# DLRM tower: embedding gathers, pairwise field interactions and a top network

A Trainium2 kernel in raw Bass, and a series of changes to it. Each change is traced through the code, then its result is given.

The kernel handles 2048 rows as 8 rounds of two 128-row tiles, each tile in four quarters of seven chunks plus one "left" use. The sync queue loads ids, constants and context and stores `y`; the GpSimd queue gathers 39 embedding fields per tile into `x_rows`. The vector queue turns each tile, splits it into three bfloat16 parts together with the scalar queue, and multiplies `left` by the selected operand into a four-slot `product` ring. The tensor queue selects operands into two alternating `selected_ps` tensors, sums products in `hidden_ps` and runs transposes, grams and the top network through two `aux_ps` banks, which the scalar queue empties. Counting semaphores order work across the queues; the waited values come from round and tile numbers and from `Count` objects that the vector, scalar and tensor queues advance in step.

## The inputs

The reference program's inputs, by name, type and shape:

~~~text
dense_ctx: float32 [2048, 16]
ids: int32 [2048, 39]
tbl_0: float32 [1000, 32]
tbl_1: float32 [12500, 32]
tbl_2: float32 [1250, 32]
tbl_3: float32 [1250, 32]
tbl_4: float32 [1000, 32]
tbl_5: float32 [12500, 32]
tbl_6: float32 [1250, 32]
tbl_7: float32 [125000, 32]
tbl_8: float32 [1000, 32]
tbl_9: float32 [1000, 32]
tbl_10: float32 [125000, 32]
tbl_11: float32 [12500, 32]
tbl_12: float32 [125000, 32]
tbl_13: float32 [1250, 32]
tbl_14: float32 [125000, 32]
tbl_15: float32 [1250, 32]
tbl_16: float32 [1000, 32]
tbl_17: float32 [125000, 32]
tbl_18: float32 [1000, 32]
tbl_19: float32 [12500, 32]
tbl_20: float32 [1000, 32]
tbl_21: float32 [1250, 32]
tbl_22: float32 [12500, 32]
tbl_23: float32 [1250, 32]
tbl_24: float32 [1250, 32]
tbl_25: float32 [1250, 32]
tbl_26: float32 [125000, 32]
tbl_27: float32 [1250, 32]
tbl_28: float32 [1250, 32]
tbl_29: float32 [125000, 32]
tbl_30: float32 [1000, 32]
tbl_31: float32 [1000, 32]
tbl_32: float32 [1250, 32]
tbl_33: float32 [12500, 32]
tbl_34: float32 [1250, 32]
tbl_35: float32 [1000, 32]
tbl_36: float32 [1000, 32]
tbl_37: float32 [1000, 32]
tbl_38: float32 [1000, 32]
W_top1: float32 [208, 512]
b_top1: float32 [512]
W_top2: float32 [512, 256]
b_top2: float32 [256]
W_top3: float32 [256, 1]
L0_rec_W1: float32 [1521, 128]
L0_rec_W2: float32 [2496, 128]
~~~

## The kernel

This version passes the check below.

~~~python
from contextlib import ExitStack
import concourse.bass as bass
from concourse import mybir
F32 = mybir.dt.float32
BF16 = mybir.dt.bfloat16
I32 = mybir.dt.int32
ALU = mybir.AluOpType
ACT = mybir.ActivationFunctionType
FIELDS = 39
DIM = 32
BATCH = 2048
TILE = 128
GROUPS = 4
BLOCKS = TILE // GROUPS
ROUNDS = BATCH // (2 * TILE)
QUARTERS = 4
QCOLS = TILE * DIM // QUARTERS
QBLOCKS = BLOCKS // QUARTERS
HALF = QCOLS // 2
HID = 64
FIN2 = 128
COPIES = 3
ROWS = COPIES * FIELDS
SHIFTS = (FIELDS + 1) // 2
CHUNKS = -(-SHIFTS // COPIES)
LAST_ROWS = (SHIFTS - COPIES * (CHUNKS - 1)) * FIELDS
HALF_F = (FIELDS + 1) // 2
PADDED = 2 * HALF_F
GCOLS = 2 * GROUPS * HALF_F
GRAM_BATCHES = (3, 3, 2)
RING = 4
TOP1, TOP2, CTX = 512, 256, 16
M1, M2 = TOP1 // 128, TOP2 // 128
PAIR = 2 * TILE
A_AT = 5
USES = CHUNKS + 1
SPREAD_AT = {False: {0: (0, 1), 1: (2,), 2: (3,), 3: (4,)}, True: {0: (0, 1, 2, 3, 4)}}
AUX_ROUND = 2 * (QUARTERS + QUARTERS * (1 + len(GRAM_BATCHES))) + 6
AUX_END = 1 + len(GRAM_BATCHES) + 6
Y_COPY = 2 * (1 + len(GRAM_BATCHES)) + 6
Y_LAST = AUX_END - QUARTERS
class Count:
    def __init__(self, start, n=0):
        self.start, self.n = start, n
    def next(self):
        self.n += 1
        return self.n
    def value(self, n=None):
        return self.start + (self.n if n is None else n)
def aux_start(i):
    return i * AUX_ROUND - (AUX_END - QUARTERS)
def product_rows(chunk):
    return LAST_ROWS if chunk == CHUNKS - 1 else ROWS
def uses_of_quarter():
    return [*range(A_AT), "left", *range(A_AT, CHUNKS)]
def dlrm_tower(nc, dense_t, ids, tables, w1_pairs, w1_mirrored, w1_final, w2_pairs,
               w_top1, b_top1, w_top2, b_top2, w_top3, selection, ident, y):
    ctx = ExitStack()
    with ctx:
        def sb(name, shape, dt=F32):
            return ctx.enter_context(nc.sbuf_tensor(name, shape, dt))
        def pb(name, shape, dt=F32):
            return ctx.enter_context(nc.psum_tensor(name, shape, dt))
        def sem(name):
            return ctx.enter_context(nc.semaphore(name))
        w_pair = sb("w_pair", [ROWS, CHUNKS, HID])
        w_mirror = sb("w_mirror", [ROWS, CHUNKS, HID])
        w_final = sb("w_final", [128, HALF_F, HID])
        w_second = sb("w_second", [128, HALF_F, FIN2])
        wt1_z1 = sb("wt1_z1", [128, TOP1])
        wt1_z2 = sb("wt1_z2", [128, TOP1])
        wt1_ctx = sb("wt1_ctx", [CTX, TOP1])
        wt2 = sb("wt2", [128, M1, TOP2])
        wt3 = sb("wt3", [128, M2])
        bias1 = sb("bias1", [128, M1])
        bias2 = sb("bias2", [128, M2])
        select = sb("select", [ROWS, 1 + CHUNKS, 128], BF16)
        eye_bf = sb("eye_bf", [128, 128], BF16)
        eye_f = sb("eye_f", [128, 128])
        ids_sb = [sb(f"ids_sb{p}", [TILE, FIELDS], I32) for p in range(2)]
        x_rows = [sb(f"x_rows{p}", [TILE, FIELDS * DIM]) for p in range(2)]
        x_gd = [sb(f"x_gd{p}", [128, PADDED, BLOCKS]) for p in range(2)]
        x_rest = sb("x_rest", [128, BLOCKS, FIELDS])
        x_parts = sb("x_parts", [128, BLOCKS, COPIES, FIELDS], BF16)
        x_cols = [sb(f"x_cols{p}", [ROWS, QUARTERS, QCOLS], BF16) for p in range(2)]
        left = [sb(f"left{q}", [ROWS, QCOLS]) for q in range(2)]
        product = [sb(f"product{r}", [ROWS, QCOLS]) for r in range(RING)]
        hidden = [sb(f"hidden{q}", [128, HALF]) for q in range(2)]
        hx = sb("hx", [128, BLOCKS, 2 * HID])
        x_diag = sb("x_diag", [128, BLOCKS, 2, GROUPS, HALF_F])
        gram_h = sb("gram_h", [128, HALF_F, PAIR])
        gram_x = sb("gram_x", [128, HALF_F, PAIR])
        z1 = sb("z1", [128, PAIR])
        z2 = sb("z2", [128, PAIR])
        ctx_t = sb("ctx_t", [CTX, PAIR])
        top1 = sb("top1", [128, M1, PAIR])
        top2 = sb("top2", [128, M2, PAIR])
        y_sb = sb("y_sb", [1, PAIR])
        selected_ps = [pb(f"selected_ps{s}", [128, QCOLS]) for s in range(2)]
        hidden_ps = [pb(f"hidden_ps{q}", [128, HALF]) for q in range(2)]
        aux_ps = [pb(f"aux_ps{n}", [128, HALF]) for n in range(2)]
        gathers_begun = sem("gathers_begun")
        consts = sem("consts_loaded")
        casts = sem("casts_loaded")
        ids_loaded = [sem(f"ids_loaded{p}") for p in range(2)]
        gathered = [sem(f"gathered{p}") for p in range(2)]
        ctx_loaded = sem("ctx_loaded")
        cleared = sem("buffers_cleared")
        weights_ready = sem("pair_weights_summed")
        x_turned = sem("x_turned")
        high_ready = sem("high_part_ready")
        rest_ready = sem("rest_ready")
        mid_ready = sem("mid_part_ready")
        parts_ready = sem("x_parts_ready")
        spread = sem("x_spread")
        selected = sem("selected")
        left_copied = sem("left_copied")
        products = sem("products_ready")
        summed = sem("products_summed")
        hidden_copied = sem("hidden_copied")
        aux_ready = sem("aux_ready")
        aux_copied = sem("aux_copied")
        y_free = sem("y_free")
        y_stored = sem("y_stored")
        CONSTS = [
            (w_pair[:], w1_pairs), (w_mirror[:], w1_mirrored), (eye_f[:], ident), (w_final[:], w1_final), (w_second[:], w2_pairs),
            (wt1_z1[0:HID, :], w_top1[0:HID, :]), (wt1_z1[HID:2 * HID, :], w_top1[0:HID, :]),
            (wt1_z2[:], w_top1[HID:HID + FIN2, :]), (wt1_ctx[:], w_top1[HID + FIN2:, :]),
            (wt2[:], w_top2.rearrange("(m p) n -> p m n", p=128)),
            (wt3[:], w_top3), (bias1[:], b_top1), (bias2[:], b_top2),
        ]
        CASTS = [(select[:], selection), (eye_bf[:], ident)]
        block = ctx.enter_context(nc.Block())
        @block.sync
        def _(sp):
            def load_ids(i, p):
                sp.dma_start(ids_sb[p][:], ids[bass.ds((2 * i + p) * TILE, TILE), :])\
                  .then_inc(ids_loaded[p], 16)
            def load_ctx(i):
                sp.dma_start(ctx_t[:], dense_t[:, bass.ds(i * PAIR, PAIR)]).then_inc(ctx_loaded, 16)
            def store_y(i):
                last = isinstance(i, int) and i == ROUNDS
                sp.wait_ge(aux_copied, aux_start(i) + (Y_LAST if last else Y_COPY))
                sp.dma_start(y[:, bass.ds((i - 1) * PAIR, PAIR)], y_sb[:]).then_inc(y_stored, 16)
                sp.wait_ge(y_stored, 16 * i)
                sp.sem_inc(y_free, 1)
            def round_(i):
                for p in range(2):
                    sp.wait_ge(gathered[p], 16 * FIELDS * i)
                    load_ids(i, p)
                store_y(i)
                load_ctx(i)
            for p in range(2):
                load_ids(0, p)
            for dst, src in CONSTS:
                sp.dma_start(dst, src).then_inc(consts, 16)
            load_ctx(0)
            with sp.Fori(1, ROUNDS) as i:
                round_(i)
            store_y(ROUNDS)
        @block.gpsimd
        def _(pool):
            def gather(i, p, first):
                if not first:
                    pool.wait_ge(x_turned, 2 * i + p - 1)
                pool.wait_ge(ids_loaded[p], 16 * (i + 1))
                pool.sem_inc(gathers_begun, 1)
                for f in range(FIELDS):
                    pool.indirect_dma_start(
                        out=x_rows[p][:, f * DIM:(f + 1) * DIM], out_offset=None,
                        in_=tables[f], in_offset=bass.IndirectOffsetOnAxis(ap=ids_sb[p][:, f:f + 1], axis=0),
                    ).then_inc(gathered[p], 16)
            for dst, src in CASTS:
                pool.dma_start(dst, src).then_inc(casts, 16)
            for p in range(2):
                gather(0, p, True)
            with pool.Fori(1, ROUNDS) as i:
                for p in range(2):
                    gather(i, p, False)
        @block.vector
        def _(dve):
            def turn(i, p):
                dve.wait_ge(gathered[p], 16 * FIELDS * (i + 1))
                nc.vector.transpose(x_gd[p][:, 0:FIELDS, :].rearrange("p f l -> p (f l)"),
                                    x_rows[p][:]).then_inc(x_turned, 1)
            def rest(t, p):
                dve.wait_ge(high_ready, t + 1)
                nc.vector.tensor_tensor(x_rest[:], x_gd[p][:, 0:FIELDS, :].rearrange("p f l -> p l f"),
                                        x_parts[:, :, 0, :], ALU.subtract).then_inc(rest_ready, 1)
            def low(t):
                dve.wait_ge(mid_ready, t + 1)
                nc.vector.tensor_tensor(x_parts[:, :, 2, :], x_rest[:], x_parts[:, :, 1, :],
                                        ALU.subtract).then_inc(parts_ready, 1)
            def round_(i, first=False, last=False):
                sel = Count(2 * QUARTERS * USES * i + 1)
                prod = Count(2 * QUARTERS * CHUNKS * i)
                lefts = Count(2 * QUARTERS * i)
                for p in range(2):
                    more = not (last and p == 1)
                    i_next, p_next = (i, 1) if p == 0 else (i + 1, 0)
                    t_next = 2 * i + p + 1
                    for q in range(QUARTERS):
                        lefts.next()
                        for use in uses_of_quarter():
                            sel.next()
                            if use == "left":
                                continue
                            n = prod.next()
                            rows = product_rows(use)
                            if use == 0:
                                dve.wait_ge(left_copied, lefts.value())
                            skipped = int(not more and q == QUARTERS - 1 and use >= A_AT)
                            dve.wait_ge(selected, sel.value() - skipped)
                            if not first or n > RING:
                                dve.wait_ge(summed, prod.value() - RING)
                            nc.vector.tensor_tensor(
                                product[(n - 1) % RING][0:rows, :], left[q % 2][0:rows, :],
                                selected_ps[sel.n % 2][0:rows, :], ALU.mult).then_inc(products, 1)
                            if more and (q, use) == (0, 0):
                                if not (first and p == 0):
                                    dve.wait_ge(spread, t_next - 1)
                                turn(i_next, p_next)
                            if more and (q, use) == (0, 4):
                                rest(t_next, p_next)
                            if more and (q, use) == (1, 1):
                                low(t_next)
            for p in range(2):
                nc.vector.memset(x_gd[p][:, FIELDS:PADDED, :], 0.0).then_inc(cleared, 1)
            nc.vector.memset(hx[:, :, HID + FIELDS:2 * HID], 0.0).then_inc(cleared, 1)
            nc.vector.memset(x_diag[:].rearrange("p l a g f -> p (l a g f)"), 0.0).then_inc(cleared, 1)
            nc.vector.memset(y_sb[:], 0.0).then_inc(y_free, 1)
            dve.wait_ge(consts, 16 * len(CONSTS))
            nc.vector.tensor_tensor(w_pair[:], w_pair[:], w_mirror[:], ALU.add).then_inc(weights_ready, 1)
            turn(0, 0)
            rest(0, 0)
            low(0)
            round_(0, first=True)
            with dve.Fori(1, ROUNDS - 1) as i:
                round_(i)
            round_(ROUNDS - 1, last=True)
        @block.scalar
        def _(act):
            def copy(out, in_):
                return nc.scalar.activation(out, in_, ACT.Copy)
            def high(t, p):
                act.wait_ge(x_turned, t + 1)
                copy(x_parts[:, :, 0, :], x_gd[p][:, 0:FIELDS, :].rearrange("p f l -> p l f"))\
                    .then_inc(high_ready, 1)
            def mid(t):
                act.wait_ge(rest_ready, t + 1)
                copy(x_parts[:, :, 1, :], x_rest[:]).then_inc(mid_ready, 1)
            def spread_x(p, part):
                if part == 0:
                    copy(hx[:, :, HID:HID + FIELDS], x_gd[p][:, 0:FIELDS, :].rearrange("p f l -> p l f"))
                    return
                rows = slice(DIM * (part - 1), DIM * part)
                last = copy(x_diag[rows, :, :, part - 1, :],
                            x_gd[p][rows, :, :].rearrange("p (f a) l -> p l a f", a=2))
                if part == GROUPS:
                    last.then_inc(spread, 1)
            def take_left(sel, q, ahead=1):
                act.wait_ge(selected, sel.value(sel.n + ahead))
                copy(left[q % 2][:], selected_ps[(sel.n + ahead) % 2][0:ROWS, :]).then_inc(left_copied, 1)
            def take_hidden(n_summed, q):
                act.wait_ge(summed, n_summed)
                copy(hidden[q % 2][:], hidden_ps[q % 2][:]).then_inc(hidden_copied, 1)
            def aux(counts, work):
                n = counts.next()
                act.wait_ge(aux_ready, counts.value())
                work(aux_ps[(n - 1) % 2]).then_inc(aux_copied, 1)
            def x_turn(counts, p, q):
                aux(counts, lambda bank: copy(x_cols[p][:, q, :], bank[:].bitcast(BF16)[0:ROWS, :]))
            def hidden_turn(counts, q):
                out = hx[:, q * QBLOCKS:(q + 1) * QBLOCKS, 0:HID].rearrange("p (c m) k -> p m c k", c=2)
                aux(counts, lambda bank: copy(out, bank[:].rearrange("p (m c k) -> p m c k", c=2, k=HID)))
            def grams(counts, p, q, b):
                n = GRAM_BATCHES[b]
                l0 = q * QBLOCKS + sum(GRAM_BATCHES[:b])
                def work(bank):
                    view = bank[:, 0:n * GCOLS].rearrange("p (l a g f) -> p a l g f", a=2, g=GROUPS, f=HALF_F)
                    for to, rows in ((gram_h, 0), (gram_x, HID)):
                        cols = to[:, :, TILE * p:TILE * (p + 1)].rearrange("p f (g l) -> p l g f", g=GROUPS)
                        for a in range(2):
                            last = copy(cols[HID * a:HID * (a + 1), l0:l0 + n, :, :],
                                        view[rows:rows + HID, a, :, :, :])
                    return last
                aux(counts, work)
            def round_end(counts, step, i):
                def relu(out, bank, m0, bias, ms):
                    for k in range(ms):
                        last = nc.scalar.activation(out[:, m0 + k, :], bank[:, k * PAIR:(k + 1) * PAIR],
                                                    ACT.Relu, bias=bias[:, m0 + k:m0 + k + 1])
                    return last
                if step == "z":
                    aux(counts, lambda bank: copy(z2[:], bank[:, 0:PAIR]))
                    aux(counts, lambda bank: copy(z1[:], bank[:, 0:PAIR]))
                elif step == "top1":
                    aux(counts, lambda bank: relu(top1, bank, 0, bias1, 2))
                    aux(counts, lambda bank: relu(top1, bank, 2, bias1, 2))
                elif step == "top2":
                    aux(counts, lambda bank: relu(top2, bank, 0, bias2, 2))
                else:
                    act.wait_ge(y_free, i)
                    aux(counts, lambda bank: copy(y_sb[:], bank[0:1, 0:PAIR]))
            def quarter_end(counts, p, q):
                hidden_turn(counts, q)
                for b in range(len(GRAM_BATCHES)):
                    grams(counts, p, q, b)
            def round_(i, first=False, last=False):
                sel = Count(2 * QUARTERS * USES * i + 1)
                prod = Count(2 * QUARTERS * CHUNKS * i)
                aux_n = Count(QUARTERS if first else aux_start(i))
                for p in range(2):
                    more = not (last and p == 1)
                    i_next, p_next = (i, 1) if p == 0 else (i + 1, 0)
                    t = 2 * i + p
                    for q in range(QUARTERS):
                        before = (p, q - 1) if q else (1 - p, QUARTERS - 1)
                        has_before = not (first and (p, q) == (0, 0))
                        end_of_round = not first and (p, q) == (0, 1)
                        for pos, use in enumerate(uses_of_quarter()):
                            sel.next()
                            if pos == 0:
                                if has_before:
                                    take_hidden(prod.value(), before[1])
                            if q == 1:
                                for part in SPREAD_AT[end_of_round].get(pos, ()):
                                    spread_x(p, part)
                            if pos == 0 and end_of_round:
                                round_end(aux_n, "z", i)
                            if pos == 1 and q >= 2 and more:
                                x_turn(aux_n, p_next, 2 * (q - 2))
                            if pos == 2 and q >= 2 and more:
                                x_turn(aux_n, p_next, 2 * (q - 2) + 1)
                            if pos == 2 and q == 0 and more:
                                high(t + 1, p_next)
                            if pos == 3:
                                if has_before:
                                    hidden_turn(aux_n, before[1])
                                if end_of_round:
                                    round_end(aux_n, "top1", i)
                            if pos == 4 and (more or q < QUARTERS - 1):
                                take_left(sel, q + 1)
                            if pos == 4 and has_before:
                                grams(aux_n, *before, 0)
                            if pos == 6:
                                if has_before:
                                    grams(aux_n, *before, 1)
                                if end_of_round:
                                    round_end(aux_n, "top2", i)
                            if pos == 7:
                                if q == 0 and more:
                                    mid(t + 1)
                                if has_before:
                                    grams(aux_n, *before, 2)
                                if end_of_round:
                                    round_end(aux_n, "y", i)
                            if use != "left":
                                prod.next()
                return aux_n
            act.wait_ge(cleared, 4)
            act.wait_ge(consts, 16 * len(CONSTS))
            high(0, 0)
            mid(0)
            aux_n = Count(0)
            for q in range(QUARTERS):
                x_turn(aux_n, 0, q)
                if q == 0:
                    take_left(Count(1), 0, ahead=0)
            round_(0, first=True)
            with act.Fori(1, ROUNDS - 1) as i:
                round_(i)
            aux_n = round_(ROUNDS - 1, last=True)
            take_hidden(2 * QUARTERS * CHUNKS * ROUNDS, QUARTERS - 1)
            quarter_end(aux_n, 1, QUARTERS - 1)
            for step in ("z", "top1", "top2", "y"):
                round_end(aux_n, step, ROUNDS)
        @block.tensor
        def _(pe):
            def aux(counts, work, needs=None):
                n = counts.next()
                least = n - 2 if needs is None else max(n - 2, needs)
                if not isinstance(counts.start, int) or counts.start + least > 0:
                    pe.wait_ge(aux_copied, counts.value(least))
                work(aux_ps[(n - 1) % 2]).then_inc(aux_ready, 1)
                return n
            def x_turn(counts, t, p, q):
                if q == 0:
                    pe.wait_ge(parts_ready, t + 1)
                def work(bank):
                    for m in range(QBLOCKS):
                        last = nc.tensor.transpose(
                            bank[:].bitcast(BF16)[0:ROWS, m * 128:(m + 1) * 128],
                            x_parts[:, q * QBLOCKS + m, :, :].rearrange("p c f -> p (c f)"), eye_bf[:])
                    return last
                aux(counts, work)
            def hidden_turn(counts, n_copied, q):
                pe.wait_ge(hidden_copied, n_copied)
                def work(bank):
                    for m in range(HALF // 128):
                        cols = slice(m * 128, (m + 1) * 128)
                        last = nc.tensor.transpose(bank[:, cols], hidden[q % 2][:, cols], eye_f[:])
                    return last
                return aux(counts, work)
            def grams(counts, turned, n_spread, q, b):
                if b == 0:
                    pe.wait_ge(spread, n_spread)
                l0 = q * QBLOCKS + sum(GRAM_BATCHES[:b])
                def work(bank):
                    for m in range(GRAM_BATCHES[b]):
                        last = nc.tensor.matmul(
                            bank[:, m * GCOLS:(m + 1) * GCOLS], hx[:, l0 + m, :],
                            x_diag[:, l0 + m, :, :, :].rearrange("p a g f -> p (a g f)"),
                            start=True, stop=True)
                    return last
                return aux(counts, work, turned)
            def z_step(counts, needs):
                def second(bank):
                    for f in range(HALF_F):
                        last = nc.tensor.matmul(bank[:, 0:PAIR], w_second[:, f, :], gram_h[:, f, :],
                                                start=f == 0, stop=f == HALF_F - 1)
                    return last
                def first_(bank):
                    for f in range(HALF_F):
                        half = f % 2
                        last = nc.tensor.matmul(bank[HID * half:HID * (half + 1), 0:PAIR],
                                                w_final[:, f, :], gram_x[:, f, :],
                                                start=f < 2, stop=f >= HALF_F - 2)
                    return last
                aux(counts, second, needs)
                return aux(counts, first_, needs)
            def top1_step(counts, needs, i):
                pe.wait_ge(ctx_loaded, 16 * i)
                for h in range(2):
                    def work(bank):
                        for k in range(2):
                            cols = slice((2 * h + k) * 128, (2 * h + k + 1) * 128)
                            out = bank[:, k * PAIR:(k + 1) * PAIR]
                            nc.tensor.matmul(out, wt1_z1[:, cols], z1[:], start=True, stop=False)
                            nc.tensor.matmul(out, wt1_z2[:, cols], z2[:], start=False, stop=False)
                            last = nc.tensor.matmul(out, wt1_ctx[:, cols], ctx_t[:], start=False, stop=True)
                        return last
                    n = aux(counts, work, needs)
                return n
            def top2_step(counts, needs):
                def work(bank):
                    for k in range(M2):
                        out = bank[:, k * PAIR:(k + 1) * PAIR]
                        for m in range(M1):
                            last = nc.tensor.matmul(out, wt2[:, m, k * 128:(k + 1) * 128], top1[:, m, :],
                                                    start=m == 0, stop=m == M1 - 1)
                    return last
                return aux(counts, work, needs)
            def y_step(counts, needs):
                def work(bank):
                    for m in range(M2):
                        last = nc.tensor.matmul(bank[0:1, 0:PAIR], wt3[:, m:m + 1], top2[:, m, :],
                                                start=m == 0, stop=m == M2 - 1)
                    return last
                aux(counts, work, needs)
            def select_into(n_selected, what, p, q):
                chunk = 0 if what == "left" else 1 + what
                for h in range(2):
                    last = nc.tensor.matmul(selected_ps[n_selected % 2][:, h * HALF:(h + 1) * HALF],
                                            select[:, chunk, :], x_cols[p][:, q, h * HALF:(h + 1) * HALF],
                                            start=True, stop=True)
                last.then_inc(selected, 1)
            def sum_products(n, chunk, q):
                rows = product_rows(chunk)
                for c in range(2):
                    last = nc.tensor.matmul(hidden_ps[q % 2][HID * c:HID * (c + 1), :],
                                            w_pair[0:rows, chunk, :],
                                            product[(n - 1) % RING][0:rows, c * HALF:(c + 1) * HALF],
                                            start=chunk == 0, stop=chunk == CHUNKS - 1)
                last.then_inc(summed, 1)
            def round_(i, first=False, last=False):
                sel = Count(2 * QUARTERS * USES * i + 1)
                prod = Count(2 * QUARTERS * CHUNKS * i)
                lefts = Count(2 * QUARTERS * i + 1)
                hid = Count(2 * QUARTERS * i)
                aux_n = Count(QUARTERS if first else aux_start(i))
                order = [(p, q, use) for p in range(2) for q in range(QUARTERS) for use in uses_of_quarter()]
                order += [(2, 0, 0), (2, 0, 1)]
                for n_use, (p, q, use) in enumerate(order[:-2]):
                    pos = n_use % USES
                    more = not (last and p == 1)
                    t = 2 * i + p
                    before = (p, q - 1) if q else (1 - p, QUARTERS - 1)
                    has_before = not (first and (p, q) == (0, 0))
                    end_of_round = not first and (p, q) == (0, 1)
                    if use == "left":
                        lefts.next()
                        if more or q < QUARTERS - 1:
                            pe.wait_ge(left_copied, lefts.value())
                    else:
                        n = prod.next()
                        pe.wait_ge(products, prod.value())
                    p2, q2, use2 = order[n_use + 2]
                    if use2 == "left":
                        q2 += 1
                    p2, q2 = p2 + q2 // QUARTERS, q2 % QUARTERS
                    if not (last and p2 == 2):
                        if (q2, use2) in ((0, "left"), (1, "left"), (2, "left"), (3, "left")):
                            if q2 == 0:
                                pe.wait_ge(aux_copied, aux_n.value(x_turned_n))
                        select_into(sel.n + 2 + 1, use2, p2 % 2, q2)
                    sel.next()
                    if use != "left":
                        if use == 0 and (not first or p or q >= 2):
                            pe.wait_ge(hidden_copied, hid.value() - 1)
                        sum_products(n, use, q)
                    if pos == 0 and end_of_round:
                        z_n = z_step(aux_n, gram_n)
                    if pos in (0, 1) and q >= 2 and more:
                        x_turn(aux_n, t + 1, 1 - p, 2 * (q - 2) + pos)
                        x_turned_n = aux_n.n
                    if pos == 2:
                        if has_before:
                            turned_n = hidden_turn(aux_n, hid.value(), before[1])
                        if end_of_round:
                            top_n = top1_step(aux_n, z_n, i)
                    if has_before and pos in (4, 6, 7):
                        b = (4, 6, 7).index(pos)
                        n_spread = t + 1 if q else t
                        gram_n = grams(aux_n, turned_n, n_spread, before[1], b)
                    if end_of_round and pos == 6:
                        top_n = top2_step(aux_n, top_n)
                    if end_of_round and pos == 7:
                        y_step(aux_n, top_n)
                    if pos == USES - 1:
                        hid.next()
                return aux_n
            pe.wait_ge(consts, 16 * len(CONSTS))
            pe.wait_ge(casts, 16 * len(CASTS))
            pe.wait_ge(cleared, 4)
            pe.wait_ge(weights_ready, 1)
            aux_n = Count(0)
            for q in range(QUARTERS):
                x_turn(aux_n, 0, 0, q)
                if q == 0:
                    pe.wait_ge(aux_copied, 1)
                    select_into(0, "left", 0, 0)
                    select_into(1, 0, 0, 0)
            pe.wait_ge(aux_copied, QUARTERS)
            pe.wait_ge(left_copied, 1)
            select_into(2, 1, 0, 0)
            round_(0, first=True)
            with pe.Fori(1, ROUNDS - 1) as i:
                round_(i)
            aux_n = round_(ROUNDS - 1, last=True)
            turned_n = hidden_turn(aux_n, 2 * QUARTERS * ROUNDS, QUARTERS - 1)
            for b in range(len(GRAM_BATCHES)):
                gram_n = grams(aux_n, turned_n, 2 * ROUNDS, QUARTERS - 1, b)
            z_n = z_step(aux_n, gram_n)
            top_n = top1_step(aux_n, z_n, ROUNDS)
            top_n = top2_step(aux_n, top_n)
            y_step(aux_n, top_n)
def build(nc, a, out):
    dlrm_tower(nc, a["dense_t"], a["ids"], [a[f"tbl_{f}"] for f in range(FIELDS)], a["w1_pairs"],
               a["w1_mirrored"], a["w1_final"], a["w2_pairs"], a["w_top1"], a["b_top1"], a["w_top2"],
               a["b_top2"], a["w_top3"], a["selection"], a["ident"], out)
def lay_out(inputs):
    import numpy as np
    w1 = np.asarray(inputs["L0_rec_W1"]).reshape(FIELDS, FIELDS, 2 * HID)
    w2 = np.asarray(inputs["L0_rec_W2"]).reshape(FIELDS, HID, FIN2)
    i = np.arange(FIELDS)
    pairs = np.zeros((COPIES, FIELDS, CHUNKS, HID), np.float32)
    mirrored = np.zeros((COPIES, FIELDS, CHUNKS, HID), np.float32)
    selection = np.zeros((COPIES, FIELDS, 1 + CHUNKS, 128), np.float32)
    for a in range(COPIES):
        selection[:, i, 0, a * FIELDS + i] = 1.0
        for c in range(CHUNKS):
            shift = COPIES * c + a
            if shift >= SHIFTS:
                continue
            j = (i + shift) % FIELDS
            pairs[a, :, c] = w1[i, j, :HID]
            if shift:
                mirrored[a, :, c] = w1[j, i, :HID]
            selection[:, j, 1 + c, a * FIELDS + i] = 1.0
    final = np.zeros((HALF_F, 2, HID, HID), np.float32)
    second = np.zeros((HALF_F, 2, HID, FIN2), np.float32)
    for f in range(FIELDS):
        final[f // 2, f % 2, :FIELDS] = w1[:, f, HID:]
        second[f // 2, f % 2] = w2[f]
    arrays = {
        "dense_t": np.asarray(inputs["dense_ctx"]).T,
        "ids": np.asarray(inputs["ids"]),
        "w1_pairs": pairs.reshape(ROWS, CHUNKS, HID),
        "w1_mirrored": mirrored.reshape(ROWS, CHUNKS, HID),
        "w1_final": final.transpose(1, 2, 0, 3).reshape(128, HALF_F, HID),
        "w2_pairs": second.transpose(1, 2, 0, 3).reshape(128, HALF_F, FIN2),
        "w_top1": np.asarray(inputs["W_top1"]),
        "b_top1": np.asarray(inputs["b_top1"]).reshape(M1, 128).T,
        "w_top2": np.asarray(inputs["W_top2"]),
        "b_top2": np.asarray(inputs["b_top2"]).reshape(M2, 128).T,
        "w_top3": np.asarray(inputs["W_top3"]).reshape(M2, 128).T,
        "selection": selection.reshape(ROWS, 1 + CHUNKS, 128),
        "ident": np.eye(128, dtype=np.float32),
    }
    for f in range(FIELDS):
        arrays[f"tbl_{f}"] = np.asarray(inputs[f"tbl_{f}"])
    return {k: np.ascontiguousarray(v) for k, v in arrays.items()}
def kernel(**inputs):
    import concourse.bacc as bacc
    from concourse.bass_utils import run_bass_kernel_spmd
    arrays = lay_out(inputs)
    nc = bacc.Bacc("TRN2", target_bir_lowering=False, num_devices=1)
    args = {}
    for name, v in arrays.items():
        args[name] = nc.dram_tensor(f"in_{name}", v.shape, mybir.dt.from_np(v.dtype), kind="ExternalInput").ap()
    out = nc.dram_tensor("y_out", (1, BATCH), F32, kind="ExternalOutput").ap()
    build(nc, args, out)
    r = run_bass_kernel_spmd(nc, [{f"in_{k}": v for k, v in arrays.items()}], core_ids=[0])
    return r.results[0]["y_out"].reshape(BATCH, 1)
~~~

## The check

Each version is built for the chip and then run in the instruction-level simulator with its race detector on. The run must end, and the outputs must be finite and agree with the reference within bounds. A version can fail by a data race (a PSUM bank conflict among them), a semaphore race, a deadlock, NaN or inf, wrong values, a read of memory that it has not written, or a refusal by the build. The simulator fills memory that was never written with NaN and refuses most reads of bytes that still belong to an earlier tile.

## Change 1, to the kernel above

~~~diff
--- before.py
+++ after.py
@@ -366,7 +366,7 @@
             for q in range(QUARTERS):
                 x_turn(aux_n, 0, q)
                 if q == 0:
-                    take_left(Count(1), 0, ahead=0)
+                    take_left(Count(1), 0)
             round_(0, first=True)
             with act.Fori(1, ROUNDS - 1) as i:
                 round_(i)
@@ -531,7 +531,6 @@
                         hid.next()
                 return aux_n
             pe.wait_ge(consts, 16 * len(CONSTS))
-            pe.wait_ge(casts, 16 * len(CASTS))
             pe.wait_ge(cleared, 4)
             pe.wait_ge(weights_ready, 1)
             aux_n = Count(0)
~~~

The first `take_left` on the scalar queue now uses the default `ahead=1`, and the tensor queue no longer waits on `casts` before its first `x_turn`. Two things are to be checked: whether the first copy into `left[0]` reads the `selected_ps` bank that `select_into(0, "left", 0, 0)` fills, and whether every tensor read of `select` and `eye_bf` is ordered after the `CASTS` loads.

At startup the tensor queue calls `select_into(0, "left", 0, 0)` and then `select_into(1, 0, 0, 0)`. The target is `selected_ps[n_selected % 2]`, so the left operand lands in index 0 at `selected` 1 and chunk 0 lands in index 1 at `selected` 2. `Count(1)` has n = 0, so with `ahead=1` the scalar queue waits for 2 and copies `selected_ps[(0 + 1) % 2]`, index 1. The accesses are ordered: the first product waits for `left_copied`, and the next write of index 1 waits for `products` 1. The content is chunk 0's: row 39a + i holds field (i + a) mod 39 instead of field i.

Both `CASTS` DMAs are issued before the gathers. The first transpose waits for `parts_ready`, a chain reaching back to `gathered[0]` at 39 × 16 = 624. The Trainium skill's DMA page says all 16 engines post each GpSimd increment, as a strongly ordered write behind that engine's earlier writes. `select` and `eye_bf` have therefore landed.

Quarter 0 of tile 0 multiplies by a wrong `left[0]`, so blocks 0–7 in four groups, 32 rows, come out wrong.

Verdict: it gives wrong values.

Result: the version gave wrong values.

~~~text
output 0 (2048, 1): relative error 1.523e-01 (under 2e-2 is asked for); farthest at (5, 0): 1.656568169593811 for -0.634955108165741
~~~

## Change 2, to the kernel above

~~~diff
--- before.py
+++ after.py
@@ -34,7 +34,6 @@
 PAIR = 2 * TILE
 A_AT = 5
 USES = CHUNKS + 1
-SPREAD_AT = {False: {0: (0, 1), 1: (2,), 2: (3,), 3: (4,)}, True: {0: (0, 1, 2, 3, 4)}}
 AUX_ROUND = 2 * (QUARTERS + QUARTERS * (1 + len(GRAM_BATCHES))) + 6
 AUX_END = 1 + len(GRAM_BATCHES) + 6
 Y_COPY = 2 * (1 + len(GRAM_BATCHES)) + 6
@@ -216,13 +215,13 @@
                             nc.vector.tensor_tensor(
                                 product[(n - 1) % RING][0:rows, :], left[q % 2][0:rows, :],
                                 selected_ps[sel.n % 2][0:rows, :], ALU.mult).then_inc(products, 1)
-                            if more and (q, use) == (0, 0):
+                            if more and (q, use) == (0, CHUNKS - 1):
                                 if not (first and p == 0):
                                     dve.wait_ge(spread, t_next - 1)
                                 turn(i_next, p_next)
-                            if more and (q, use) == (0, 4):
+                            if more and (q, use) == (1, 3):
                                 rest(t_next, p_next)
-                            if more and (q, use) == (1, 1):
+                            if more and (q, use) == (1, CHUNKS - 1):
                                 low(t_next)
             for p in range(2):
                 nc.vector.memset(x_gd[p][:, FIELDS:PADDED, :], 0.0).then_inc(cleared, 1)
@@ -249,18 +248,16 @@
             def mid(t):
                 act.wait_ge(rest_ready, t + 1)
                 copy(x_parts[:, :, 1, :], x_rest[:]).then_inc(mid_ready, 1)
-            def spread_x(p, part):
-                if part == 0:
-                    copy(hx[:, :, HID:HID + FIELDS], x_gd[p][:, 0:FIELDS, :].rearrange("p f l -> p l f"))
-                    return
-                rows = slice(DIM * (part - 1), DIM * part)
-                last = copy(x_diag[rows, :, :, part - 1, :],
-                            x_gd[p][rows, :, :].rearrange("p (f a) l -> p l a f", a=2))
-                if part == GROUPS:
-                    last.then_inc(spread, 1)
-            def take_left(sel, q, ahead=1):
-                act.wait_ge(selected, sel.value(sel.n + ahead))
-                copy(left[q % 2][:], selected_ps[(sel.n + ahead) % 2][0:ROWS, :]).then_inc(left_copied, 1)
+            def spread_x(p):
+                copy(hx[:, :, HID:HID + FIELDS], x_gd[p][:, 0:FIELDS, :].rearrange("p f l -> p l f"))
+                for g in range(GROUPS):
+                    rows = slice(DIM * g, DIM * (g + 1))
+                    last = copy(x_diag[rows, :, :, g, :],
+                                x_gd[p][rows, :, :].rearrange("p (f a) l -> p l a f", a=2))
+                last.then_inc(spread, 1)
+            def take_left(sel, q):
+                act.wait_ge(selected, sel.value())
+                copy(left[q % 2][:], selected_ps[sel.n % 2][0:ROWS, :]).then_inc(left_copied, 1)
             def take_hidden(n_summed, q):
                 act.wait_ge(summed, n_summed)
                 copy(hidden[q % 2][:], hidden_ps[q % 2][:]).then_inc(hidden_copied, 1)
@@ -323,34 +320,33 @@
                             if pos == 0:
                                 if has_before:
                                     take_hidden(prod.value(), before[1])
-                            if q == 1:
-                                for part in SPREAD_AT[end_of_round].get(pos, ()):
-                                    spread_x(p, part)
-                            if pos == 0 and end_of_round:
-                                round_end(aux_n, "z", i)
+                                if q == 1:
+                                    spread_x(p)
+                                if end_of_round:
+                                    round_end(aux_n, "z", i)
                             if pos == 1 and q >= 2 and more:
                                 x_turn(aux_n, p_next, 2 * (q - 2))
                             if pos == 2 and q >= 2 and more:
                                 x_turn(aux_n, p_next, 2 * (q - 2) + 1)
-                            if pos == 2 and q == 0 and more:
+                            if pos == 2 and q == 1 and more:
                                 high(t + 1, p_next)
                             if pos == 3:
                                 if has_before:
                                     hidden_turn(aux_n, before[1])
                                 if end_of_round:
                                     round_end(aux_n, "top1", i)
-                            if pos == 4 and (more or q < QUARTERS - 1):
-                                take_left(sel, q + 1)
                             if pos == 4 and has_before:
                                 grams(aux_n, *before, 0)
+                            if use == "left" and (more or q < QUARTERS - 1):
+                                take_left(sel, q + 1)
                             if pos == 6:
                                 if has_before:
                                     grams(aux_n, *before, 1)
                                 if end_of_round:
                                     round_end(aux_n, "top2", i)
+                                if q == 1 and more:
+                                    mid(t + 1)
                             if pos == 7:
-                                if q == 0 and more:
-                                    mid(t + 1)
                                 if has_before:
                                     grams(aux_n, *before, 2)
                                 if end_of_round:
@@ -366,7 +362,7 @@
             for q in range(QUARTERS):
                 x_turn(aux_n, 0, q)
                 if q == 0:
-                    take_left(Count(1), 0, ahead=0)
+                    take_left(Count(1), 0)
             round_(0, first=True)
             with act.Fori(1, ROUNDS - 1) as i:
                 round_(i)
~~~

The next tile's turn and three-way split move later, `spread_x` becomes one call, and `take_left` moves to the "left" use without `ahead`. Two things are to be checked: whether the waits on `x_turned`, `high_ready`, `rest_ready`, `mid_ready` and `parts_ready` form no cycle across the queues, and whether each `take_left` waits for, and reads the bank of, its own left selection.

For tile t, `turn` follows the product at (0, 6) and for t > 1 waits for `spread` t − 1, raised in tile t − 2. `high` stands at scalar position 2 of quarter 1, behind work that needs products only through (1, 0). `rest` follows (1, 3). `mid` stands at position 6, behind `take_left` and two gram copies; these need products through chunk 5 of quarter 1, which the vector queue issues after `rest` and before `low` at (1, 6). The tensor queue waits for `parts_ready` first at quarter 2, position 0. Each wait points to earlier work in this order, so no cycle forms.

In quarter k of round 0, the "left" use has `sel.n` = 8k + 6, so `take_left` waits for 8k + 7 and reads index 0. The tensor queue issues that selection at position 3 as `select_into` number 8k + 6, index 0; with three startup selections it is the (8k + 7)th. Later rounds add 64 to both counts. At startup `Count(1)` gives value 1 and index 0, matching `select_into(0, "left", 0, 0)`. After each left selection, index 0 is next rewritten only after that copy's `left_copied`.

Verdict: it passes the check.

Result: the version passed the check.

## Change 3, on top of change 2

~~~diff
--- before.py
+++ after.py
@@ -53,7 +53,7 @@
 def uses_of_quarter():
     return [*range(A_AT), "left", *range(A_AT, CHUNKS)]
 def dlrm_tower(nc, dense_t, ids, tables, w1_pairs, w1_mirrored, w1_final, w2_pairs,
-               w_top1, b_top1, w_top2, b_top2, w_top3, selection, ident, y):
+               w_top1, b_top1, w_top2, b_top2, w_top3, selection, ident_bf, ident_f, y):
     ctx = ExitStack()
     with ctx:
         def sb(name, shape, dt=F32):
@@ -100,7 +100,6 @@
         aux_ps = [pb(f"aux_ps{n}", [128, HALF]) for n in range(2)]
         gathers_begun = sem("gathers_begun")
         consts = sem("consts_loaded")
-        casts = sem("casts_loaded")
         ids_loaded = [sem(f"ids_loaded{p}") for p in range(2)]
         gathered = [sem(f"gathered{p}") for p in range(2)]
         ctx_loaded = sem("ctx_loaded")
@@ -122,13 +121,13 @@
         y_free = sem("y_free")
         y_stored = sem("y_stored")
         CONSTS = [
-            (w_pair[:], w1_pairs), (w_mirror[:], w1_mirrored), (eye_f[:], ident), (w_final[:], w1_final), (w_second[:], w2_pairs),
+            (w_pair[:], w1_pairs), (w_mirror[:], w1_mirrored), (select[:], selection),
+            (eye_bf[:], ident_bf), (eye_f[:], ident_f), (w_final[:], w1_final), (w_second[:], w2_pairs),
             (wt1_z1[0:HID, :], w_top1[0:HID, :]), (wt1_z1[HID:2 * HID, :], w_top1[0:HID, :]),
             (wt1_z2[:], w_top1[HID:HID + FIN2, :]), (wt1_ctx[:], w_top1[HID + FIN2:, :]),
             (wt2[:], w_top2.rearrange("(m p) n -> p m n", p=128)),
             (wt3[:], w_top3), (bias1[:], b_top1), (bias2[:], b_top2),
         ]
-        CASTS = [(select[:], selection), (eye_bf[:], ident)]
         block = ctx.enter_context(nc.Block())
         @block.sync
         def _(sp):
@@ -160,17 +159,14 @@
         @block.gpsimd
         def _(pool):
             def gather(i, p, first):
+                pool.wait_ge(ids_loaded[p], 16 * (i + 1))
                 if not first:
                     pool.wait_ge(x_turned, 2 * i + p - 1)
-                pool.wait_ge(ids_loaded[p], 16 * (i + 1))
-                pool.sem_inc(gathers_begun, 1)
                 for f in range(FIELDS):
                     pool.indirect_dma_start(
                         out=x_rows[p][:, f * DIM:(f + 1) * DIM], out_offset=None,
                         in_=tables[f], in_offset=bass.IndirectOffsetOnAxis(ap=ids_sb[p][:, f:f + 1], axis=0),
                     ).then_inc(gathered[p], 16)
-            for dst, src in CASTS:
-                pool.dma_start(dst, src).then_inc(casts, 16)
             for p in range(2):
                 gather(0, p, True)
             with pool.Fori(1, ROUNDS) as i:
@@ -527,7 +523,6 @@
                         hid.next()
                 return aux_n
             pe.wait_ge(consts, 16 * len(CONSTS))
-            pe.wait_ge(casts, 16 * len(CASTS))
             pe.wait_ge(cleared, 4)
             pe.wait_ge(weights_ready, 1)
             aux_n = Count(0)
@@ -554,9 +549,10 @@
 def build(nc, a, out):
     dlrm_tower(nc, a["dense_t"], a["ids"], [a[f"tbl_{f}"] for f in range(FIELDS)], a["w1_pairs"],
                a["w1_mirrored"], a["w1_final"], a["w2_pairs"], a["w_top1"], a["b_top1"], a["w_top2"],
-               a["b_top2"], a["w_top3"], a["selection"], a["ident"], out)
+               a["b_top2"], a["w_top3"], a["selection"], a["ident_bf"], a["ident_f"], out)
 def lay_out(inputs):
     import numpy as np
+    import ml_dtypes
     w1 = np.asarray(inputs["L0_rec_W1"]).reshape(FIELDS, FIELDS, 2 * HID)
     w2 = np.asarray(inputs["L0_rec_W2"]).reshape(FIELDS, HID, FIN2)
     i = np.arange(FIELDS)
@@ -591,8 +587,9 @@
         "w_top2": np.asarray(inputs["W_top2"]),
         "b_top2": np.asarray(inputs["b_top2"]).reshape(M2, 128).T,
         "w_top3": np.asarray(inputs["W_top3"]).reshape(M2, 128).T,
-        "selection": selection.reshape(ROWS, 1 + CHUNKS, 128),
-        "ident": np.eye(128, dtype=np.float32),
+        "selection": selection.reshape(ROWS, 1 + CHUNKS, 128).astype(ml_dtypes.bfloat16),
+        "ident_bf": np.eye(128, dtype=ml_dtypes.bfloat16),
+        "ident_f": np.eye(128, dtype=np.float32),
     }
     for f in range(FIELDS):
         arrays[f"tbl_{f}"] = np.asarray(inputs[f"tbl_{f}"])
~~~

The selection matrix and the identity for `eye_bf` arrive as bfloat16 and load through `CONSTS`, `casts` goes, and `gather` swaps its waits and drops its increment of `gathers_begun`. Two things are to be checked: whether the tensor queue's wait on `consts` covers the loads of `select` and `eye_bf`, and whether `selection` and `ident_bf` reach the sync queue's DMAs in their destinations' dtype.

`CONSTS` now has 15 entries, and the sync queue issues each with `.then_inc(consts, 16)`. No other line increments `consts`, so `16 * len(CONSTS)` = 240 is reached only when all 15 transfers have posted their full 16. The tensor queue waits for that before its first `x_turn` and `select_into`, so every read of `eye_bf` and `select` follows their loads. No remaining line names `casts`, and none waits on `gathers_begun`. In `gather` both waits still precede the indirect DMAs.

`lay_out` makes `selection` with `.astype(ml_dtypes.bfloat16)` and `ident_bf` with that dtype; `np.ascontiguousarray` keeps it, and `mybir.dt.from_np(v.dtype)` gives it to the DRAM tensor. `build` passes `selection`, `ident_bf`, `ident_f` in the signature's order, and `select` and `eye_bf` are `BF16`, `eye_f` is `F32`. The Trainium skill's DMA page reserves casting transfers for the GpSimd queue; here source and destination dtypes agree, so the sync queue can carry them. The values are 0 and 1, exact in bfloat16.

Verdict: it passes the check.

Result: the version passed the check.

## Change 4, on top of change 3

~~~diff
--- before.py
+++ after.py
@@ -98,7 +98,6 @@
         selected_ps = [pb(f"selected_ps{s}", [128, QCOLS]) for s in range(2)]
         hidden_ps = [pb(f"hidden_ps{q}", [128, HALF]) for q in range(2)]
         aux_ps = [pb(f"aux_ps{n}", [128, HALF]) for n in range(2)]
-        gathers_begun = sem("gathers_begun")
         consts = sem("consts_loaded")
         ids_loaded = [sem(f"ids_loaded{p}") for p in range(2)]
         gathered = [sem(f"gathered{p}") for p in range(2)]
@@ -159,9 +158,10 @@
         @block.gpsimd
         def _(pool):
             def gather(i, p, first):
-                pool.wait_ge(ids_loaded[p], 16 * (i + 1))
                 if not first:
                     pool.wait_ge(x_turned, 2 * i + p - 1)
+                    pool.wait_ge(ids_loaded[p], 16 * (i + 1))
+                pool.wait_ge(ids_loaded[p], 16)
                 for f in range(FIELDS):
                     pool.indirect_dma_start(
                         out=x_rows[p][:, f * DIM:(f + 1) * DIM], out_offset=None,
@@ -204,8 +204,7 @@
                             rows = product_rows(use)
                             if use == 0:
                                 dve.wait_ge(left_copied, lefts.value())
-                            skipped = int(not more and q == QUARTERS - 1 and use >= A_AT)
-                            dve.wait_ge(selected, sel.value() - skipped)
+                            dve.wait_ge(selected, sel.value())
                             if not first or n > RING:
                                 dve.wait_ge(summed, prod.value() - RING)
                             nc.vector.tensor_tensor(
@@ -358,7 +357,7 @@
             for q in range(QUARTERS):
                 x_turn(aux_n, 0, q)
                 if q == 0:
-                    take_left(Count(1), 0)
+                    take_left(Count(0, 1), 0)
             round_(0, first=True)
             with act.Fori(1, ROUNDS - 1) as i:
                 round_(i)
@@ -530,11 +529,11 @@
                 x_turn(aux_n, 0, 0, q)
                 if q == 0:
                     pe.wait_ge(aux_copied, 1)
-                    select_into(0, "left", 0, 0)
-                    select_into(1, 0, 0, 0)
+                    select_into(1, "left", 0, 0)
+                    select_into(2, 0, 0, 0)
             pe.wait_ge(aux_copied, QUARTERS)
             pe.wait_ge(left_copied, 1)
-            select_into(2, 1, 0, 0)
+            select_into(3, 1, 0, 0)
             round_(0, first=True)
             with pe.Fori(1, ROUNDS - 1) as i:
                 round_(i)
~~~

Startup selections are renumbered from one, the first `take_left` uses `Count(0, 1)`, `skipped` is removed, and `gather` reorders its waits. Two things are to be checked: whether the startup `select_into` calls fill the `selected_ps` banks that the first `left` copy and first products read, and whether each `selected` count awaited in the last quarter is reached.

The startup calls now fill index 1 with "left" (`selected` 1), index 0 with chunk 0 (`selected` 2) and index 1 with chunk 1 (`selected` 3). `take_left(Count(0, 1), 0)` waits for 1 and reads index 1, the left selection. The vector queue's first use has `sel.n` = 1: it waits for `left_copied` 1 and `selected` 2, then reads `selected_ps[1]`, which is not chunk 0. The tensor queue waits for `aux_copied` 4 and the same `left_copied` 1, then runs `select_into(3, 1, 0, 0)` into index 1. Its first wait on `products` comes later, inside `round_(0, first=True)`. That write and the first product's read of `selected_ps1` share a bank with no order between them; the Trainium skill's PSUM page says the hardware does not arbitrate this.

The last product awaits 449 + 64 = 513. The tensor queue supplies 3 + 7 × 64 + 61 = 512, since round 7 omits three selections for a following tile. That wait would never be met, but it lies in round 7; the conflict comes first, at the first product.

Verdict: it fails with a data race.

Result: the version failed with a data race.

~~~text
PsumBankConflict: PSUM bank conflict (core 0): PE WRITE(selected_ps1) and the earlier DVE READ(selected_ps1) both use PSUM bank 2, partitions 0-31, and nothing orders them: the earlier instruction is DVE instruction #10 and engine PE is only synchronized with DVE instructions through #9. Two engines may not access one 2048-byte PSUM bank within the same 32-partition quadrant at the same time, reads included and whether or not their bytes overlap (here partitions 0-116 on DVE and 0-127 on PE): the bank is one single-ported RAM per partition and the hardware does not arbitrate. On trn2 the NEFF runs to completion and NRT reports TRAINIUM_NC_ERROR_TYPE_PSUM_COLLISION (NRT_EXEC_COMPLETED_WITH_ERR, code 1004), a colliding read can return corrupted data and a colliding Activation or DVE write is mostly dropped; measured for every pairing of a PE write, an Activation read or write and a DVE read or write in one block, clean across quadrants and across banks. Order the two with a semaphore wait, or put them on different banks. (neuron-cc's scheduler fences such pairs, in a pass concourse does not run; Tile serializes the accesses to each PSUM bank.)
[cut]
~~~

## Change 5, on top of change 3

~~~diff
--- before.py
+++ after.py
@@ -98,7 +98,6 @@
         selected_ps = [pb(f"selected_ps{s}", [128, QCOLS]) for s in range(2)]
         hidden_ps = [pb(f"hidden_ps{q}", [128, HALF]) for q in range(2)]
         aux_ps = [pb(f"aux_ps{n}", [128, HALF]) for n in range(2)]
-        gathers_begun = sem("gathers_begun")
         consts = sem("consts_loaded")
         ids_loaded = [sem(f"ids_loaded{p}") for p in range(2)]
         gathered = [sem(f"gathered{p}") for p in range(2)]
@@ -204,8 +203,7 @@
                             rows = product_rows(use)
                             if use == 0:
                                 dve.wait_ge(left_copied, lefts.value())
-                            skipped = int(not more and q == QUARTERS - 1 and use >= A_AT)
-                            dve.wait_ge(selected, sel.value() - skipped)
+                            dve.wait_ge(selected, sel.value())
                             if not first or n > RING:
                                 dve.wait_ge(summed, prod.value() - RING)
                             nc.vector.tensor_tensor(
@@ -358,7 +356,7 @@
             for q in range(QUARTERS):
                 x_turn(aux_n, 0, q)
                 if q == 0:
-                    take_left(Count(1), 0)
+                    take_left(Count(0, 1), 0)
             round_(0, first=True)
             with act.Fori(1, ROUNDS - 1) as i:
                 round_(i)
~~~

The unused `gathers_begun` is deleted, the vector queue waits for `sel.value()` without `skipped`, and the first `take_left` uses `Count(0, 1)`. Two things are to be checked: whether the tensor queue issues enough selections in the last quarter to meet every wait on `selected`, and whether the first `left[0]` copy reads the `selected_ps` bank holding the startup "left" selection.

In round 7 the vector queue's `sel` starts at 2 × 4 × 8 × 7 + 1 = 449, so its final use, the 64th, waits for `selected` 513. The tensor queue issues 3 selections at startup, 64 in each of rounds 0 to 6, and 61 in round 7, where `if not (last and p2 == 2)` drops the next tile's left operand and two chunks. The total is 512, so the last product would park its queue for ever.

At startup `select_into(0, "left", 0, 0)` writes `selected_ps[0]` and raises `selected` to 1; `select_into(1, 0, 0, 0)` follows with no wait and writes `selected_ps[1]`. `Count(0, 1)` has start 0 and n 1, so `take_left` waits for `sel.value()` = 1 and reads `selected_ps[sel.n % 2]`, index 1. Count 1 vouches only for index 0. The scalar read of `selected_ps1` therefore meets the tensor queue's matmuls into the same bank and partitions, with nothing ordering them. This happens before any round begins, hence ahead of the missing 513th count.

Verdict: it fails with a data race.

Result: the version failed with a data race.

~~~text
PsumBankConflict: PSUM bank conflict (core 0): Activation READ(selected_ps1) and the earlier PE WRITE(selected_ps1) both use PSUM bank 2, partitions 0-31, and nothing orders them: the earlier instruction is PE instruction #11 and engine Activation is only synchronized with PE instructions through #10. Two engines may not access one 2048-byte PSUM bank within the same 32-partition quadrant at the same time, reads included and whether or not their bytes overlap (here partitions 0-127 on PE and 0-116 on Activation): the bank is one single-ported RAM per partition and the hardware does not arbitrate. On trn2 the NEFF runs to completion and NRT reports TRAINIUM_NC_ERROR_TYPE_PSUM_COLLISION (NRT_EXEC_COMPLETED_WITH_ERR, code 1004), a colliding read can return corrupted data and a colliding Activation or DVE write is mostly dropped; measured for every pairing of a PE write, an Activation read or write and a DVE read or write in one block, clean across quadrants and across banks. Order the two with a semaphore wait, or put them on different banks. (neuron-cc's scheduler fences such pairs, in a pass concourse does not run; Tile serializes the accesses to each PSUM bank.)
[cut]
~~~

## Change 6, to the kernel above

~~~diff
--- before.py
+++ after.py
@@ -144,10 +144,11 @@
                 sp.dma_start(y[:, bass.ds((i - 1) * PAIR, PAIR)], y_sb[:]).then_inc(y_stored, 16)
                 sp.wait_ge(y_stored, 16 * i)
                 sp.sem_inc(y_free, 1)
-            def round_(i):
+            def next_ids(i):
                 for p in range(2):
                     sp.wait_ge(gathered[p], 16 * FIELDS * i)
                     load_ids(i, p)
+            def round_(i):
                 store_y(i)
                 load_ctx(i)
             for p in range(2):
@@ -155,8 +156,11 @@
             for dst, src in CONSTS:
                 sp.dma_start(dst, src).then_inc(consts, 16)
             load_ctx(0)
-            with sp.Fori(1, ROUNDS) as i:
+            next_ids(1)
+            with sp.Fori(1, ROUNDS - 1) as i:
+                next_ids(i + 1)
                 round_(i)
+            round_(ROUNDS - 1)
             store_y(ROUNDS)
         @block.gpsimd
         def _(pool):
~~~

The sync queue loads the next round's ids one iteration earlier, ahead of `store_y` and `load_ctx`, and peels the last round from its loop. Two things are to be checked: whether `ids_sb[p]` is reloaded only after all gathers reading it have completed, and whether the `gathered` waits in `next_ids(i + 1)` can be met without the `store_y(i)` and `load_ctx(i)` behind them.

Each gather adds 39 × 16 = 624 to `gathered[p]`. `next_ids(i + 1)` waits for 624 × (i + 1), the total of rounds 0 to i. Round i + 1's gather cannot contribute, because it waits for `ids_loaded[p]` at 16 × (i + 2), which needs this very load. So `ids_sb[p]` is overwritten only after every gather using it has completed. Loads for rounds 0 and 1 stand outside the loop and the loop covers 2 to 7, eight per parity for eight gathers.

The later of the two gathers awaited, `gather(i, 1)`, needs ids from `next_ids(i)`, one iteration back (for i = 1, just ahead of the loop), and `x_turned` 2i. Tile 2i − 1 is turned in round i − 1, after the first product of quarter 0. End-of-round steps in rounds through i − 1 need at most `load_ctx(i - 2)` and a `y_free` count from `store_y(i - 2)`, both ahead of `next_ids(i + 1)` on the sync queue. `store_y(i)` and `load_ctx(i)` serve rounds i and i + 1, so the waits are met without them.

Verdict: it passes the check.

Result: the version passed the check.
